# A change to a kernel

A Trainium2 kernel in raw Bass. Each change is traced through the code before it is run; then its result is given, and at the end why.

## The inputs

The reference program's inputs, by name, type and shape:

~~~text
L0_attn_u: float32 [1, 1024, 256]
L0_attn_in_proj_w: float32 [1288, 256]
L0_attn_out_proj_w: float32 [256, 512]
L0_attn_D: float32 [8]
L0_attn_dt_bias: float32 [8]
L0_attn_A_log: float32 [8]
L0_attn_bnorm_w: float32 [128]
L0_attn_cnorm_w: float32 [128]
L0_attn_ln_w: float32 [256]
L0_attn_ln_b: float32 [256]
L0_ffn_gate_w: float32 [64, 256]
L0_ffn_wg: float32 [64, 256, 96]
L0_ffn_wu: float32 [64, 256, 96]
L0_ffn_wd: float32 [64, 96, 256]
L0_c: float32 [1, 256]
L0_wmod: float32 [256, 1536]
L1_attn_wq_comp: float32 [256, 64]
L1_attn_wq_up: float32 [64, 2048]
L1_attn_wk: float32 [256, 128]
L1_attn_wv: float32 [256, 128]
L1_attn_q_norm_w: float32 [128]
L1_attn_k_norm_w: float32 [128]
L1_attn_sink_logit: float32 [16]
L1_attn_out_w1: float32 [4, 512, 256]
L1_attn_out_w2: float32 [1024, 256]
L1_ffn_gate_W_packed: int32 [2048, 128]
L1_ffn_gate_scales: float32 [2048, 8]
L1_ffn_up_W_packed: int32 [2048, 128]
L1_ffn_up_scales: float32 [2048, 8]
L1_ffn_down_W_packed: int32 [256, 1024]
L1_ffn_down_scales: float32 [256, 64]
L1_c: float32 [1, 256]
L1_wmod: float32 [256, 1536]
~~~

## The kernel

This version passes the check below. Parts that the changes do not touch are left out, as marked.

~~~python
import numpy as np
import concourse.bass as bass
from concourse import mybir
from contextlib import ExitStack
ARENA = 53100
def adaln_two_layers(nc, x_in, w_in, w_out, gate_w, wgu, wd, wmod, ccol, cols, rows, sinks, rope, consts,
                     wqc, wqup, wkv, w1, w2, gpk, upk, dpk, gsc, usc, dsc, out):
    f32, bf16, i16, i32, u32, f16 = (mybir.dt.float32, mybir.dt.bfloat16, mybir.dt.int16, mybir.dt.int32,
                                     mybir.dt.uint32, mybir.dt.float16)
    ALU = mybir.AluOpType
    ACT = mybir.ActivationFunctionType
    AX = mybir.AxisListType.X
    P = 128
    T = x_in.shape[0] // P
    DM = x_in.shape[1]
    KC = DM // P
    DI, H, HD, N = 512, 8, 64, 128
    E, CAP, TOPK, FI = 64, 64, 8, 96
    NOWHERE = 8192.0
    SLOTS = E * CAP
    xin = nc.dram_tensor("expert_in", (SLOTS, DM), f32, kind="Internal").ap()
    yex = nc.dram_tensor("expert_out", (SLOTS, DM), f32, kind="Internal").ap()
    ctx = ExitStack()
    with ctx:
        def sem(name):
            return ctx.enter_context(nc.semaphore(name))
        with nc.sbuf_tensor("arena", [P, ARENA], f32) as arena:
            pass
        bank = [ctx.enter_context(nc.psum_tensor(f"bank{i}", [P, 512], f32)) for i in range(8)]
        def at(offset, *dims, parts=P):
            n = int(np.prod(dims))
            assert offset + n <= ARENA, (offset, dims)
            v = arena[0:parts, offset:offset + n]
            if len(dims) == 2:
                v = v.rearrange("p (a b) -> p a b", b=dims[1])
            elif len(dims) == 3:
                v = v.rearrange("p (a b c) -> p a b c", b=dims[1], c=dims[2])
            return v
        def over(v, n):
            return v.unsqueeze(2).to_broadcast([v.shape[0], v.shape[1], n])
        def under(v, n):
            return v.unsqueeze(1).to_broadcast([v.shape[0], n, v.shape[1]])
# ... lines 43 to 46 left out
        ident, tri, tri_strict, mask_ssd, mask_first, mask_win = (con[:, i, :] for i in range(6))
# ... lines 48 to 56 left out
        eps5, eps6, one_c = at(small + 44, 1), at(small + 45, 1), at(small + 46, 1)
# ... lines 58 to 68 left out
        rope_s = at(10048, T, 64)
# ... lines 70 to 98 left out
        XB = X0 + 5120
# ... lines 100 to 109 left out
        un_ready, rowsT_mm, rowsT_ready = sem("un_ready"), sem("rowsT_mm"), sem("rowsT_ready")
# ... lines 111 to 119 left out
        NS = 13
        PAIR = 4 * KC * FI + 2 * DM
# ... lines 122 to 124 left out
        NX = 4
# ... lines 126 to 131 left out
        NG = E // 4
# ... lines 133 to 154 left out
        MLP = 2048
        NT = MLP // P
        wg_s, wu_s = at(B0, 2, MLP), at(B0 + 4096, 2, MLP)
        wdn_s = at(B0 + 8192, NT, DM)
        QC = 512
# ... lines 160 to 163 left out
        NQ = 3 * MLP // QC
        NEARLY, PACE = 1, 1.5
        DEC_LOADS = [sum((48 if m >= 8 else 32) for m in range(n % 2, n + 1, 2)) for n in range(NQ)]
        NH, QD, WIN = 16, 64, 64
        PR = NH // 2
# ... lines 169 to 171 left out
        qk = at(D0, NH + 1, P)
        kT = at(D0 + 2176, WIN + T * P)
        Vw = [at(D0 + 3264 + 128 * i, P) for i in range(4)]
        PT = at(D0 + 3776, PR, P)
        wqup_s = at(X0, NH * P, parts=QD)
        hT = at(X0 + 2048, KC, WIN + T * P)
        tmp = at(X0 + 4224, NH + 1, P)
        qT = at(X0 + 6400, 2, NH, WIN)
        Pb = [at(X0 + 8448, PR, P), at(2048 + 4 * DM, PR, P)]
        aT = [at(X0 + 9472, NH, P), at(A0 + 8192, NH, P)]
        qcT = at(A1 + 1024, P, parts=QD)
        sm = small + 660
        ssq, rq = at(sm, NH + 1), at(sm + 20, NH + 1)
        st1, mv1, rs1 = at(sm + 40, 6), at(sm + 48, 2), at(sm + 50, 1)
        st4, mv4, rs4 = at(sm + 104, 6), at(sm + 112, 2), at(sm + 114, 1)
        mx, es, den = ([at(sm + 56 + 8 * i + 24 * b, PR) for b in range(2)] for i in range(3))
        pk_loaded = [sem(f"pk_loaded{i}") for i in range(2)]
        dec_done = sem("dec_done")
        pads = sem("pads")
        mom_ready, mom_rstd, ha_ready, qcT_mm, qcT_ready, kv_mm, k_copied, v_ready = map(
            sem, ["mom_ready", "mom_rstd", "ha_ready", "qcT_mm", "qcT_ready", "kv_mm", "k_copied", "v_ready"])
        q_mm, q_copied, sq_ready, ssq_ready, rq_ready, qn_ready, rope_dve, rope_pool = map(
            sem, ["q_mm", "q_copied", "sq_ready", "ssq_ready", "rq_ready", "qn_ready", "rope_dve", "rope_pool"])
        qT_mm, qT_ready, s_mm, mx_ready, p_ready, pn_ready, PT_mm, PT_ready, av_mm, av_ready = map(
            sem, ["qT_mm", "qT_ready", "s_mm", "mx_ready", "p_ready", "pn_ready", "PT_mm", "PT_ready", "av_mm", "av_ready"])
        sq_pool, w12_mm, w12_ready, out_mm, mom4_ready, mom4_rstd = map(
            sem, ["sq_pool", "w12_mm", "w12_ready", "out_mm", "mom4_ready", "mom4_rstd"])
# ... lines 199 to 207 left out
        gap = ctx.enter_context(nc.sbuf_tensor("gap", [P, A0], f32))
        for n, (start, name) in enumerate(places):
            end = places[n + 1][0] if n + 1 < len(places) else ARENA
            v = ctx.enter_context(nc.sbuf_tensor(f"{name or 'gap'}_{n}", [P, end - start], f32r if name else f32))
            if name:
                split.append((start, end, v))
        def rounded(v):
            last = v.offset + sum(step * (count - 1) for step, count in list(v.ap)[1:])
            start, end, tensor = next(a for a in split if a[0] <= v.offset and last < a[1])
            return bass.AP(tensor, v.offset - start, [[end - start, P]] + [list(d) for d in list(v.ap)[1:]])
# ... lines 218 to 244 left out
            def load_pair(q, sp=sp):
                i = q % NS
                if q >= NS:
                    sp.wait_ge(down_mm, (q - NS) // 2 + 1)
                sp.dma_start(wgu_s[i].rearrange("p a b -> p (a b)"), wgu[q]).then_inc(w_loaded[i], 16)
                sp.dma_start(wd_s[i].rearrange("p a b -> p (a b)"), wd[q]).then_inc(w_loaded[i], 16)
# ... lines 251 to 292 left out
        def _(pool):
# ... lines 294 to 302 left out
            def by_head(v):
                return v.rearrange("p (a b) -> p a b", b=HD)
# ... lines 305 to 309 left out
            for t in range(T - 1):
                pool.tensor_tensor(by_head(xdec[t]), by_head(xs[:, t, :]), over(dec[:, t, :], HD), ALU.mult).then_inc(xdec_ready, 1)
            pool.wait_ge(mod_rest_ready, 1)
            pool.wait_ge(ld_wout, 16)
            pool.tensor_tensor(w_out_s, w_out_s, under(mod[0][:, 2, :], 4), ALU.mult).then_inc(wout_ready, 1)
            pool.wait_ge(un_ready, T)
            for t in range(T):
                pool.tensor_tensor(h[:, t, :], h[:, t, :], mod[0][:, 2, :], ALU.mult).then_inc(pool_chain, 1)
                pool.wait_ge(pool_chain, t + 1)
                pool.tensor_tensor(x[:, t, :], x[:, t, :], h[:, t, :], ALU.add).then_inc(xh_ready, 1)
            pool.wait_ge(xin_zeroed, 16)
            for t in range(T):
# ... lines 322 to 325 left out
            def load_rows(g):
                if g >= NX:
                    pool.wait_ge(xgT_mm, g - NX + 1)
                pool.dma_start(xg[g % NX], xin[4 * CAP * g:4 * CAP * (g + 1), :].rearrange("(q p) c -> p q c", p=P))\
                    .then_inc(xg_loaded[g % NX], 16)
            pool.wait_ge(scattered, 16 * T * TOPK)
            for g in range(NX):
                load_rows(g)
# ... lines 334 to 339 left out
            for i in range(3):
                pool.wait_ge(ob_stored[i], 16 * len(range(i, NG, 3)))
            pool.wait_ge(down_mm, NG)
            def gather(t):
                if t >= 2:
                    pool.wait_ge(x2_ready, t - 1)
                for k in range(TOPK):
                    pool.indirect_dma_start(gath[t % 2][:, k, :], None, yex, bass.IndirectOffsetOnAxis(gather8[:, t, k:k + 1], 0),
                                            bounds_check=SLOTS - 1, oob_is_err=False).then_inc(gathered[t % 2], 16)
            pool.memset(kT[:, 0:WIN], 0.0).then_inc(pads, 1)
            pool.memset(hT[:, :, 0:WIN], 0.0).then_inc(pads, 1)
            gather(0)
            gather(1)
            for t in range(T):
                pool.wait_ge(q_copied, 4 * t + 2)
                if t >= 1:
                    pool.wait_ge(rope_dve, 2 * t)
                pool.tensor_tensor(tmp[:, 0:NH // 2, :], qk[:, 0:NH // 2, :], qk[:, 0:NH // 2, :], ALU.mult).then_inc(sq_pool, 1)
                if t == 0:
                    gather(2)
                pool.wait_ge(qn_ready, t + 1)
                pool.tensor_tensor(tmp[:, :, 64:96], qk[:, :, 0:32], under(rope_s[:, t, 32:64], NH + 1), ALU.mult).then_inc(rope_pool, 1)
                if t + 3 < T:
                    gather(t + 3)
            for i in range(NT):
# ... lines 365 to 371 left out
        def _(act):
            chained = [0]
            def link(ins):
                chained[0] += 1
                ins.then_inc(act_chain, 1)
                act.wait_ge(act_chain, chained[0])
            def rsqrt(o, i, scale, eps, done):
                link(act.activation(o, i, ACT.Ln, bias=eps, scale=scale))
                act.activation(o, o, ACT.Exp, scale=-0.5).then_inc(done, 1)
            act.preload_act_table_set("natural_log_exp_and_others")
            act.wait_ge(ld_c_w12, 16)
            act.activation(silu_t, ccol_s, ACT.Exp, scale=-1.0).then_inc(exp_c, 1)
            def copy_mod(n):
                act.wait_ge(mod_mm, n + 1)
                act.activation(at(4096 + 512 * n, 512), bank[4 + n % 2][:, :], ACT.Copy).then_inc(mod_copied, 1)
            act.wait_ge(pool_consts, 4)
            act.wait_ge(var_ready, 1)
# ... lines 389 to 426 left out
            def decay_matrices(t):
                act.wait_ge(csrow_mm, t + 1)
                if t >= 2:
                    act.wait_ge(Yd_mm, t - 1)
                for i in range(H):
                    ins = act.activation(Lm[:, t % 2, i * P:(i + 1) * P], bank[i // 4][:, (i % 4) * P:(i % 4 + 1) * P],
                                         ACT.Exp, bias=ncs[:, t, i:i + 1])
                ins.then_inc(L_ready, 1)
# ... lines 435 to 475 left out
            def copy_rows(g):
                act.wait_ge(xgT_mm, g + 1)
                if g >= 2:
                    act.wait_ge(gu_mm, g - 1)
                by_chunk = lambda v: v.rearrange("p (q j) c -> p j q c", j=KC)
                for j in range(KC):
                    act.activation(by_chunk(xgT[g % 2])[:, j], by_chunk(bank[g % 2].rearrange("p (a b) -> p a b", b=P))[:, j], ACT.Identity,
                                   scale=h2_cols[:, KC + j:KC + j + 1], bias=h2_cols[:, j:j + 1]).then_inc(xgT_ready, 1)
            def copy_hidden(g):
                act.wait_ge(hidT_mm, g + 1)
                if g >= 2:
                    act.wait_ge(down_mm, g - 1)
                act.activation(hidT[g % 2], bank[4 + g % 2][0:FI, 0:2 * P], ACT.Copy).then_inc(hidT_ready, 1)
            def copy_out(g):
                act.wait_ge(down_mm, g + 1)
                if g >= 3:
                    act.wait_ge(ob_stored[g % 3], 16 * (g // 3))
                act.activation(ob[g % 3].rearrange("p a b -> p (a b)"), bank[6 + g % 2][:, :], ACT.Copy).then_inc(ob_ready, 1)
            copy_rows(0)
            for g in range(NG + 1):
# ... lines 496 to 509 left out
            for q in range(NH // 2):
                act.wait_ge(w12_mm, q + 1)
                act.activation(w12_s[:, 2 * q:2 * q + 2, :].rearrange("p a b -> p (a b)"), bank[q % 4][:, :], ACT.Copy).then_inc(w12_ready, 1)
            def exp_block(b, half):
                if half == 0:
                    act.wait_ge(mx_ready, b + 1)
                    if b >= 2:
                        act.wait_ge(PT_mm, b - 1)
                for i in range(4 * half, 4 * half + 4):
                    act.activation(Pb[b % 2][:, i, :], bank[2 * (b % 2) + i // 4][:, (i % 4) * P:(i % 4 + 1) * P], ACT.Exp,
                                   bias=mx[b % 2][:, i:i + 1], accum_out=den[b % 2][:, i:i + 1])
                if half == 1:
                    act.activation(es[b % 2], es[b % 2], ACT.Exp).then_inc(p_ready, 1)
            def rows_T(t):
                act.wait_ge(rowsT_mm, 2 * T + t + 1)
                act.activation(hT[:, :, WIN + t * P:WIN + (t + 1) * P], bank[6][:, 0:DM].rearrange("p (a b) -> p a b", b=P),
                               ACT.Copy).then_inc(rowsT_ready, 1)
                act.wait_ge(qcT_mm, t + 1)
                act.activation(qcT, bank[7][0:QD, 0:P], ACT.Copy).then_inc(qcT_ready, 1)
            def copy_probs_T(b):
                act.wait_ge(PT_mm, b + 1)
                if b >= 1:
                    act.wait_ge(av_mm, b)
                for i in range(2):
                    src = bank[6 + i]
                    act.activation(PT[:, 4 * i:4 * i + 4, :].rearrange("p a b -> p (a b)"), src[:, :], ACT.Copy).then_inc(PT_ready, 1)
            def copy_attended(b):
                act.wait_ge(av_mm, b + 1)
                if b % 2 == 0 and b >= 4:
                    act.wait_ge(out_mm, b // 2 - 1)
                for i in range(2):
                    src = bank[(1, 5, 2, 3)[2 * (b % 2) + i]]
                    act.activation(aT[b // 2 % 2][:, 8 * i:8 * i + 8, 64 * (b % 2):64 * (b % 2) + 64],
                                   src[:, :].rearrange("p (a b) -> p a b", b=64), ACT.Copy).then_inc(av_ready, 1)
            act.wait_ge(mom_ready, 1)
            rsqrt(rs1, mv1[:, 1:2], 1.0, eps5, mom_rstd)
            rows_T(0)
            for s in range(-1, T + 1):
                nxt, done = s + 1, s - 2
                if 0 <= s < T:
                    exp_block(2 * s, 0)
                    exp_block(2 * s, 1)
                if nxt < T:
                    for i in range(4):
                        act.wait_ge(q_mm, 4 * nxt + i + 1)
                        if nxt >= 1 and i == 0:
                            act.wait_ge(qT_mm, 5 * nxt)
                        act.activation(qk[:, 4 * i:4 * i + 4, :].rearrange("p a b -> p (a b)"), bank[6 + i % 2][:, :],
                                       ACT.Copy).then_inc(q_copied, 1)
                    act.wait_ge(kv_mm, nxt + 1)
                    act.activation(qk[:, NH, :], bank[5][:, 0:P], ACT.Copy).then_inc(k_copied, 1)
                    if nxt >= 2:
                        act.wait_ge(av_mm, 2 * s)
                    act.activation(Vw[(2 * nxt + 1) % 4], bank[5][:, P:2 * P], ACT.Copy)
                    act.activation(Vw[(2 * nxt) % 4], bank[5][:, 2 * P:3 * P], ACT.Copy).then_inc(v_ready, 1)
                    act.wait_ge(k_copied, nxt + 1)
                    if nxt >= 1:
                        act.wait_ge(rope_dve, 2 * nxt)
                    act.activation(tmp[:, NH // 2:, :], qk[:, NH // 2:, :], ACT.Square).then_inc(sq_ready, 1)
                if s == -1:
                    act.wait_ge(mom_ready, 2)
                    rsqrt(rs1, mv1[:, 1:2], 1.0, eps5, mom_rstd)
                if 0 <= s < T:
                    copy_probs_T(2 * s)
                    exp_block(2 * s + 1, 0)
                if nxt < T:
                    act.wait_ge(ssq_ready, nxt + 1)
                    rsqrt(rq, ssq, 1.0 / P, eps6, rq_ready)
                if 0 <= s < T:
                    exp_block(2 * s + 1, 1)
                if done >= 0:
                    act.wait_ge(h4T_mm, done + 1)
                    act.activation(hT[:, :, WIN + done * P:WIN + (done + 1) * P], bank[0][:, 0:DM].rearrange("p (a b) -> p a b", b=P),
                                   ACT.Copy).then_inc(h4T_ready, 1)
                if 0 <= s < T:
                    copy_attended(2 * s)
                    copy_probs_T(2 * s + 1)
                    copy_attended(2 * s + 1)
                if nxt < T:
                    for i in range(4):
                        act.wait_ge(qT_mm, 5 * nxt + i + 1)
                        if nxt >= 1:
                            act.wait_ge(s_mm, 2 * nxt)
                        act.activation(qT[:, :, 4 * i:4 * i + 4, :].rearrange("p s a b -> p a s b"),
                                       bank[(0, 1, 5, 6)[i]][:, :].rearrange("p (a s b) -> p a s b", a=4, s=2), ACT.Copy).then_inc(qT_ready, 1)
                    act.wait_ge(qT_mm, 5 * nxt + 5)
                    act.activation(kT[:, WIN + nxt * P:WIN + (nxt + 1) * P], bank[7][:, 0:P], ACT.Copy, scale=wqk).then_inc(qT_ready, 1)
                if s + 2 < T:
                    rows_T(s + 2)
                if s + 3 < T:
                    act.wait_ge(mom_ready, s + 4)
                    rsqrt(rs1, mv1[:, 1:2], 1.0, eps5, mom_rstd)
                if 1 <= s <= T:
# ... lines 603 to 606 left out
            for n in range(2 * NT):
# ... lines 608 to 611 left out
                if n == 1:
                    act.wait_ge(h4T_mm, T)
                    act.activation(hT[:, :, WIN + (T - 1) * P:WIN + T * P], bank[4][:, 0:DM].rearrange("p (a b) -> p a b", b=P),
                                   ACT.Copy).then_inc(h4T_ready, 1)
        @block.vector
        def _(dve):
            chained = [0]
            def link(ins):
                chained[0] += 1
                ins.then_inc(dve_chain, 1)
                dve.wait_ge(dve_chain, chained[0])
            def moments(src, t, dst):
                link(dve.bn_stats(stats[:, t, :], src))
                return dve.bn_aggr(dst[:, t, :], stats[:, t, :])
            def normed(dst, src, t, m, r):
                return dve.tensor_scalar(dst, src, m[:, t, 0:1], r[:, t:t + 1], ALU.subtract, ALU.mult)
# ... lines 628 to 675 left out
            def bc_norms(t):
                dve.tensor_scalar(bn[:, t, :], bc[:, t, 0:N], rbc[:, 2 * t:2 * t + 1], None, ALU.mult).then_inc(bcn_ready, 1)
                dve.tensor_scalar(bc[:, t, N:2 * N], bc[:, t, N:2 * N], rbc[:, 2 * t + 1:2 * t + 2], None,
                                  ALU.mult).then_inc(bcn_ready, 1)
# ... lines 680 to 694 left out
            def make_M(t):
                M = Lm[:, t % 2, :].rearrange("p (a b) -> p a b", b=P)
                dve.wait_ge(L_ready, t + 1)
                dve.wait_ge(G_mm, t + 1)
                dve.tensor_tensor(M, M, under(bank[2][:, 0:P], H), ALU.mult).then_inc(M_ready, 1)
            def state_after(s):
                dve.wait_ge(st_mm, s + 1)
                new = state[:, (s + 1) % 2, :]
                if s == 0:
                    dve.tensor_copy(new, bank[5][:, :]).then_inc(state_ready, 1)
                else:
                    link(dve.tensor_tensor(hd(new), hd(state[:, s % 2, :]), over(etot[:, s, :], HD), ALU.mult))
                    dve.tensor_tensor(new, new, bank[5][:, :], ALU.add).then_inc(state_ready, 1)
            def less_maximum(t):
                logit = bank[6][:, 2 * P:2 * P + E]
                dve.wait_ge(logits_mm, t + 1)
                link(dve.tensor_reduce(rmax[:, t:t + 1], logit, AX, ALU.max))
                dve.tensor_scalar(prob[:, t, :], logit, rmax[:, t:t + 1], None, ALU.subtract).then_inc(lmax_ready, 1)
            def choose(t):
                dve.wait_ge(exp_ready, t + 1)
                link(dve.max(top8[:, t, :], prob[:, t, :]))
                link(dve.match_replace(rest, top8[:, t, :], prob[:, t, :], -1.0))
                if t >= 1:
                    dve.tensor_tensor(run_b[:, t, :], run_b[:, t - 1, :], mask_b[:, t - 1, :], ALU.add)
                dve.tensor_scalar(mask_b[:, t, :], rest, 0.0, None, ALU.is_lt).then_inc(mask_ready, 1)
            def place_rows(t):
                dve.wait_ge(pos_mm, t + 1)
                dve.wait_ge(mask_ready, t + 1)
                place = bank[5][:, 0:E]
                dve.scalar_tensor_tensor(wvalid[:, t, :], place, float(CAP), mask_b[:, t, :], ALU.is_lt, ALU.mult)
                dve.tensor_tensor(slotv[:, t, :], rows_s[:, 24:88], place, ALU.subtract).then_inc(place_read, 1)
                dve.wait_ge(place_read, t + 1)
                link(dve.tensor_tensor(slotv[:, t, :], slotv[:, t, :], wvalid[:, t, :], ALU.mult))
                link(dve.max(slot8[:, t, :], slotv[:, t, :]))
                dve.tensor_scalar(scatter8[:, t, :], slot8[:, t, :], -1.0, NOWHERE, ALU.mult, ALU.add).then_inc(slots_ready, 1)
# ... lines 730 to 816 left out
            def combine(t):
                dve.wait_ge(gathered[t % 2], 16 * TOPK * (t // 2 + 1))
                g = gath[t % 2]
                link(dve.tensor_scalar(g[:, 0, :], g[:, 0, :], w8[:, t, 0:1], None, ALU.mult))
                for k in range(1, TOPK):
                    link(dve.scalar_tensor_tensor(g[:, 0, :], g[:, k, :], w8[:, t, k:k + 1], g[:, 0, :], ALU.mult, ALU.add))
                link(dve.tensor_tensor(g[:, 1, :], g[:, 0, :], mod[0][:, 5, :], ALU.mult))
                dve.tensor_tensor(x[:, t, :], x[:, t, :], g[:, 1, :], ALU.add).then_inc(x2_ready, 1)
                dve.wait_ge(x2_ready, t + 1)
            def shift_scale(dst, t, m, mean_var, rs):
                link(dve.tensor_scalar(dst, x[:, t, :], mean_var[:, 0:1], rs, ALU.subtract, ALU.mult))
                link(dve.tensor_tensor(dst, dst, mod[1][:, m + 1, :], ALU.mult))
                return dve.tensor_tensor(dst, dst, mod[1][:, m, :], ALU.add)
            def combine_moments(t):
                combine(t)
                link(dve.bn_stats(st1, x[:, t, :]))
                dve.bn_aggr(mv1, st1).then_inc(mom_ready, 1)
            def norm_a(t):
                dve.wait_ge(mom_rstd, t + 1)
                if t >= 2:
                    dve.wait_ge(rowsT_mm, 2 * T + t - 1)
                shift_scale(h[:, t % 2, :], t, 0, mv1, rs1).then_inc(ha_ready, 1)
            def residual(t):
                dve.wait_ge(out_mm, t + 1)
                link(dve.tensor_tensor(tmp2, bank[4][:, 0:DM], mod[1][:, 2, :], ALU.mult))
                link(dve.tensor_tensor(x[:, t, :], x[:, t, :], tmp2, ALU.add))
                link(dve.bn_stats(st4, x[:, t, :]))
                dve.bn_aggr(mv4, st4).then_inc(mom4_ready, 1)
            def norm_4(t):
                dve.wait_ge(mom4_rstd, t + 1)
                if t >= 2:
                    dve.wait_ge(h4T_mm, t - 1)
                shift_scale(h[:, 2 + t % 2, :], t, 3, mv4, rs4).then_inc(h4_ready, 1)
            def maxima(b):
                m, e = mx[b % 2], es[b % 2]
                dve.wait_ge(s_mm, b + 1)
                for i in range(2):
                    ins = dve.tensor_reduce(m[:, 4 * i:4 * i + 4], bank[2 * (b % 2) + i][:, :].rearrange("p (a b) -> p a b", b=P), AX, ALU.max)
                link(ins)
                link(dve.tensor_tensor(m, m, sinks_s, ALU.max))
                link(dve.tensor_scalar(m, m, -1.0, None, ALU.mult))
                dve.tensor_tensor(e, sinks_s, m, ALU.add).then_inc(mx_ready, 1)
            def over_sums(b):
                d = den[b % 2]
                dve.wait_ge(p_ready, b + 1)
                link(dve.tensor_tensor(d, d, es[b % 2], ALU.add))
                link(dve.reciprocal(d, d))
                dve.tensor_tensor(Pb[b % 2], Pb[b % 2], over(d, P), ALU.mult).then_inc(pn_ready, 1)
            def high(dst, src):
                return dve.tensor_copy(rounded(dst), src)
            def split_rows(t, n):
                dve.wait_ge(h4T_ready, t + n)
                dst = h4_hi[t // 4][:, :, (t % 4) * P:(t % 4 + n) * P]
                src = hT[:, :, WIN + t * P:WIN + (t + n) * P]
                link(high(dst, src))
                for j in range(KC):
                    dve.tensor_tensor(rounded(src[:, j]), src[:, j], rounded(dst[:, j]), ALU.subtract).then_inc(h4_split, n)
            def weights_high(i):
                cols = slice(i * P, (i + 1) * P)
                high(gu_hi[i][:, 0], wg_s[:, :, cols])
                high(gu_hi[i][:, 1], wu_s[:, :, cols])
                high(dn_hi[i], wdn_s[:, i, :]).then_inc(w_hi_ready, 1)
            combine_moments(0)
            norm_a(0)
            for s in range(-1, T + 1):
                nxt, done = s + 1, s - 2
                if 0 <= s < T:
                    maxima(2 * s)
                    maxima(2 * s + 1)
                    over_sums(2 * s)
                if s == -1:
                    combine_moments(1)
                elif s + 2 < T:
                    norm_a(s + 2)
                if done >= 0:
                    norm_4(done)
                if nxt < T:
                    dve.wait_ge(sq_pool, nxt + 1)
                    dve.tensor_reduce(ssq[:, 0:NH // 2], tmp[:, 0:NH // 2, :], AX, ALU.add)
                    dve.wait_ge(sq_ready, nxt + 1)
                    dve.tensor_reduce(ssq[:, NH // 2:], tmp[:, NH // 2:, :], AX, ALU.add).then_inc(ssq_ready, 1)
                    dve.wait_ge(rq_ready, nxt + 1)
                    dve.tensor_tensor(qk, qk, over(rq, P), ALU.mult).then_inc(qn_ready, 1)
                if 0 <= s < T:
                    over_sums(2 * s + 1)
                if nxt < T:
                    dve.wait_ge(qn_ready, nxt + 1)
                    cos, sin = under(rope_s[:, nxt, 0:32], NH + 1), under(rope_s[:, nxt, 32:64], NH + 1)
                    dve.tensor_tensor(tmp[:, :, 0:32], qk[:, :, 0:32], cos, ALU.mult)
                    dve.tensor_tensor(tmp[:, :, 32:64], qk[:, :, 32:64], sin, ALU.mult)
                    dve.tensor_tensor(tmp[:, :, 96:128], qk[:, :, 32:64], cos, ALU.mult).then_inc(rope_dve, 1)
                    dve.wait_ge(rope_dve, 2 * nxt + 1)
                    dve.wait_ge(rope_pool, nxt + 1)
                    dve.tensor_tensor(qk[:, :, 0:32], tmp[:, :, 0:32], tmp[:, :, 32:64], ALU.subtract)
                    dve.tensor_tensor(qk[:, :, 32:64], tmp[:, :, 64:96], tmp[:, :, 96:128], ALU.add).then_inc(rope_dve, 1)
                if s == -1:
                    norm_a(1)
                if 0 <= s - 2 < 4:
                    split_rows(s - 2, 1)
                if s + 3 < T:
                    combine_moments(s + 3)
# ... lines 918 to 923 left out
            for n in range(2 * NT):
# ... lines 925 to 934 left out
                if n % NT == NT - 1:
                    half = n // NT
                    dve.wait_ge(dn_mm, n + 1)
                    for i in range(4):
# ... lines 939 to 941 left out
                        link(dve.tensor_tensor(tmp2, bank[6 + i // 2][:, (i % 2) * DM:(i % 2 + 1) * DM], mod[1][:, 5, :], ALU.mult))
                        dve.tensor_tensor(x[:, t, :], x[:, t, :], tmp2, ALU.add).then_inc(fin_ready, 1)
        @block.tensor
        def _(pe):
            def mm(o, lhsT, rhs, start=True, stop=True, **kw):
                return pe.matmul(o, lhsT, rhs, start=start, stop=stop, **kw)
            def modulation(n):
                if n >= 2:
                    pe.wait_ge(mod_copied, n - 1)
                for j in range(KC):
                    ins = mm(bank[4 + n % 2][:, :], scb[:, 2 * (n // 3) + j, :], wmod_s[:, n // 3, j, (n % 3) * 512:(n % 3 + 1) * 512],
                             start=j == 0, stop=j == KC - 1)
                ins.then_inc(mod_mm, 1)
            def project(t, o, lo, hi, done):
                for j in range(KC):
                    ins = mm(o[:, 0:hi - lo], uT[:, j, t * P:(t + 1) * P], w_in_s[:, j, lo:hi], start=j == 0, stop=j == KC - 1)
                ins.then_inc(done, 1)
# ... lines 959 to 995 left out
            def cs_rows(t):
                if t >= 1:
                    pe.wait_ge(L_ready, t)
                for i in range(H):
                    mm(bank[i // 4][:, (i % 4) * P:(i % 4 + 1) * P], dA[:, t, i:i + 1].to_broadcast([P, P]), tri,
                       start=i % 4 == 0, stop=False, skip_group_check=True)
                for i in range(2):
                    ins = mm(bank[i][:, :], ident_b, mask_ssd_b, start=False, stop=True, skip_group_check=True)
                ins.then_inc(csrow_mm, 1)
# ... lines 1005 to 1097 left out
            def rows_T(g):
                pe.wait_ge(xg_loaded[g % NX], 16 * (g // NX + 1))
                if g >= 2:
                    pe.wait_ge(xgT_ready, 2 * (g - 1))
                for q in range(2):
                    for j in range(KC):
                        ins = pe.transpose(bank[g % 2][:, (2 * q + j) * P:(2 * q + j + 1) * P], xg[g % NX][:, q, j * P:(j + 1) * P], ident)
                ins.then_inc(xgT_mm, 1)
# ... lines 1106 to 1118 left out
            def hidden_T(g):
                pe.wait_ge(hid_ready, g + 1)
                if g >= 2:
                    pe.wait_ge(hidT_ready, g - 1)
                for i in range(2):
                    ins = pe.transpose(bank[4 + g % 2][0:FI, i * P:(i + 1) * P], hid[g % 2][:, i, :], ident)
                ins.then_inc(hidT_mm, 1)
            def down(g):
                pe.wait_ge(hidT_ready, g + 1)
                if g >= 2:
                    pe.wait_ge(ob_ready, g - 1)
                for i in range(2):
                    for e in range(2):
                        ins = mm(bank[6 + g % 2][64 * e:64 * e + CAP, i * DM:(i + 1) * DM],
                                 hidT[g % 2][:, i * P + 64 * e:i * P + 64 * e + CAP], wd_s[(2 * g + i) % NS][:, e, :])
                ins.then_inc(down_mm, 1)
# ... lines 1135 to 1146 left out
            def scores(b):
                keys = kT[:, 64 * b:64 * b + P]
                for i in range(2):
                    o = bank[2 * (b % 2) + i]
                    mm(o[:, :], ident_b, mask_first_b if b == 0 else mask_win_b, start=True, stop=False, skip_group_check=True)
                    for j in range(4):
                        p = 4 * i + j
                        ins = mm(o[:, j * P:(j + 1) * P], qT[:, b % 2, 2 * p:2 * p + 2, :].rearrange("p a b -> p (a b)"), keys,
                                 start=False, stop=True, skip_group_check=True)
                ins.then_inc(s_mm, 1)
            def probs_T(b):
                pe.wait_ge(pn_ready, b + 1)
                for i in range(PR):
                    o = bank[6 + i // 4]
                    ins = pe.transpose(o[:, (i % 4) * P:(i % 4 + 1) * P], Pb[b % 2][:, i, :], ident)
                ins.then_inc(PT_mm, 1)
            def attend(b):
                pe.wait_ge(PT_ready, 2 * b + 2)
                for i in range(2):
                    ins = mm(bank[(1, 5, 2, 3)[2 * (b % 2) + i]][:, :], Vw[b % 4], PT[:, 4 * i:4 * i + 4, :])
                ins.then_inc(av_mm, 1)
            def mlp_rows_T(t, o):
                pe.wait_ge(h4_ready, t + 1)
                pair = h[:, 2 + t % 2, :].rearrange("p (k two) -> p two k", two=2)
                for j in range(2):
                    ins = pe.transpose(o[:, j * P:(j + 1) * P], pair[:, j, :], ident)
                ins.then_inc(h4T_mm, 1)
# ... lines 1174 to 1184 left out
            def states_T(t):
                pe.wait_ge(ha_ready, t + 1)
                if t >= 1:
                    pe.wait_ge(qT_ready, 5 * t - 1)
                for j in range(KC):
                    ins = pe.transpose(bank[6][:, j * P:(j + 1) * P], h[:, t % 2, j * P:(j + 1) * P], ident)
                ins.then_inc(rowsT_mm, 1)
            def queries_narrow(t):
                pe.wait_ge(rowsT_ready, 4 * T + t + 1)
                if t >= 1:
                    pe.wait_ge(qT_ready, 5 * t)
                    pe.wait_ge(q_mm, 4 * t)
                for j in range(KC):
                    ins = mm(bank[7][0:QD, 0:P], wqc_s[:, j, :], hT[:, j, WIN + t * P:WIN + (t + 1) * P], start=j == 0, stop=j == KC - 1)
                ins.then_inc(qcT_mm, 1)
            def queries(t, i):
                pe.wait_ge(qcT_ready, t + 1)
                if i >= 2:
                    pe.wait_ge(q_copied, 4 * t + i - 1)
                mm(bank[6 + i % 2][:, :], qcT, wqup_s[:, i * 512:(i + 1) * 512]).then_inc(q_mm, 1)
            def project_out(t, heads):
                for i in heads:
                    ins = mm(bank[4][:, 0:DM], aT[t % 2][:, i, :], w12_s[:, i, :], start=i == 0, stop=i == NH - 1, skip_group_check=True)
                if i == NH - 1:
                    ins.then_inc(out_mm, 1)
# ... lines 1210 to 1214 left out
            for s in range(-1, T + 1):
# ... lines 1216 to 1219 left out
                    scores(2 * s + 1)
                if nxt < T:
                    now = slice(WIN + nxt * P, WIN + (nxt + 1) * P)
                    queries(nxt, 0)
                    queries(nxt, 1)
                    if nxt >= 1:
                        pe.wait_ge(qT_ready, 5 * nxt)
                    for j in range(KC):
                        mm(bank[5][:, 0:2 * P], hT[:, j, now], wkv_s[:, j, :], start=j == 0, stop=j == KC - 1)
                    for j in range(KC):
                        ins = mm(bank[5][:, 2 * P:3 * P], hT[:, j, nxt * P:(nxt + 1) * P], wkv_s[:, j, P:2 * P], start=j == 0, stop=j == KC - 1)
                    ins.then_inc(kv_mm, 1)
                    queries(nxt, 2)
                    queries(nxt, 3)
                if 0 <= s < T:
                    if nxt < T:
                        pe.wait_ge(q_copied, 4 * (nxt + 1))
                    probs_T(2 * s)
                if last >= 0:
                    pe.wait_ge(av_ready, 4 * s)
                    if done >= 0:
                        pe.wait_ge(mom4_ready, done + 1)
                    project_out(last, range(0, 5))
                if 0 <= s < T:
                    pe.wait_ge(v_ready, min(nxt + 1, T))
                    pe.wait_ge(p_ready, 2 * s + 1)
                    attend(2 * s)
                if done >= 0:
                    mlp_rows_T(done, bank[0])
                if last >= 0:
                    project_out(last, range(5, 11))
                if 0 <= s < T:
                    pe.wait_ge(PT_ready, 4 * s + 2)
                    probs_T(2 * s + 1)
                if last >= 0:
                    project_out(last, range(11, 13))
                if 0 <= s < T:
                    attend(2 * s + 1)
                if nxt < T:
                    pe.wait_ge(rope_dve, 2 * nxt + 2)
                    pe.wait_ge(q_copied, 4 * (nxt + 1))
                    pe.wait_ge(v_ready, nxt + 1)
                    if done >= 0:
                        pe.wait_ge(h4T_ready, done + 1)
                    if s >= 0:
                        pe.wait_ge(PT_ready, 4 * s + 4)
                        pe.wait_ge(av_ready, 4 * s + 2)
                    for i in range(4):
                        for j in range(4):
                            ins = pe.transpose(bank[(0, 1, 5, 6)[i]][:, j * P:(j + 1) * P], qk[:, 4 * i + j, :], ident)
                        ins.then_inc(qT_mm, 1)
                    pe.transpose(bank[7][:, 0:P], qk[:, NH, :], ident).then_inc(qT_mm, 1)
                if last >= 0:
                    project_out(last, range(13, NH))
                if s + 2 < T:
                    states_T(s + 2)
                    queries_narrow(s + 2)
                if nxt < T:
                    pe.wait_ge(qT_ready, 5 * (nxt + 1))
                    scores(2 * nxt)
            pe.wait_ge(dec_done, NQ)
            pe.wait_ge(h4T_ready, T - 1)
            def mlp_down(n):
                half, i = n // NT, n % NT
                pe.wait_ge(it_ready, n + 1)
                if i == 0 and half == 1:
                    pe.wait_ge(fin_ready, 4)
                for j in range(4):
                    hi, lo = (v[n % 3][:, j * P:(j + 1) * P] for v in (it_hi, it))
                    for k, (l, r) in enumerate(((hi, dn_hi[i]), (hi, wdn_s[:, i, :]), (lo, dn_hi[i]))):
                        ins = mm(bank[6 + j // 2][:, (j % 2) * DM:(j % 2 + 1) * DM], rounded(l), rounded(r),
                                 start=i == 0 and j % 2 == 0 and k == 0, stop=i == NT - 1 and k == 2, skip_group_check=True)
                ins.then_inc(dn_mm, 1)
# ... lines 1293 to 1314 left out
def _layout(i):
    import numpy as np
    i = {k: np.asarray(v) for k, v in i.items()}
    P = 128
# ... lines 1319 to 1359 left out
def kernel(**inputs):
    import concourse.bacc as _bacc
    from concourse import mybir as _mybir
    from concourse.bass_utils import run_bass_kernel_spmd as _run
    nc = _bacc.Bacc("TRN2", target_bir_lowering=False, num_devices=1)
    arrays = {f"in_{n}": a for n, a in _layout(inputs).items()}
    args = [nc.dram_tensor(n, a.shape, _mybir.dt.from_np(a.dtype), kind="ExternalInput").ap() for n, a in arrays.items()]
    args.append(nc.dram_tensor("out_0", (1024, 256), _mybir.dt.float32, kind="ExternalOutput").ap())
    adaln_two_layers(nc, *args)
    r = _run(nc, [arrays], core_ids=[0])
    return r.results[0]["out_0"].reshape(1, 1024, 256)
~~~

## The check

Each version is built for the chip and then run in the instruction-level simulator with its race detector on. The run must end, and the outputs must be finite and agree with the reference within bounds. A version can fail by a data race, a semaphore race, a deadlock, NaN or inf, wrong values, a read of memory that it has not written, or a refusal by the build. The simulator fills memory that was never written with NaN and refuses most reads of bytes that still belong to an earlier tile. The race detector takes semaphore waits and drains, with what follows from them, as order. Queue order serves between TensorE's matmuls and transposes, except in the row-tile case below; on another engine it does not order a compute instruction's write after an earlier compute instruction's read, whatever the distance. It also counts as data races, when nothing orders them, two engines on one PSUM bank and 32-partition quadrant, reads included; two matmuls from different row tiles of one tiling mode into one bank and quadrant; and two Pool instructions in which different Q7 cores both read or both write the same 16 partitions, the cores being counted from each operand's start partition. A wait on an engine's compute instruction covers its earlier compute instructions. Most reads of SBUF or PSUM bytes last written under another tensor's name are refused, padding included.

## Change 1, to the kernel above

~~~diff
--- before.py
+++ after.py
@@ -181,7 +181,9 @@
         aT = [at(X0 + 9472, NH, P), at(A0 + 8192, NH, P)]
         qcT = at(A1 + 1024, P, parts=QD)
         sm = small + 660
-        ssq, rq = at(sm, NH + 1), at(sm + 20, NH + 1)
+        ssq, rq = at(sm, NH), at(sm + 20, NH)
+        rx = at(sm + 116, 2, PR)
+        ssk, rk = at(sm + 132, 1), at(sm + 133, 1)
         st1, mv1, rs1 = at(sm + 40, 6), at(sm + 48, 2), at(sm + 50, 1)
         st4, mv4, rs4 = at(sm + 104, 6), at(sm + 112, 2), at(sm + 114, 1)
         mx, es, den = ([at(sm + 56 + 8 * i + 24 * b, PR) for b in range(2)] for i in range(3))
@@ -190,8 +192,8 @@
         pads = sem("pads")
         mom_ready, mom_rstd, ha_ready, qcT_mm, qcT_ready, kv_mm, k_copied, v_ready = map(
             sem, ["mom_ready", "mom_rstd", "ha_ready", "qcT_mm", "qcT_ready", "kv_mm", "k_copied", "v_ready"])
-        q_mm, q_copied, sq_ready, ssq_ready, rq_ready, qn_ready, rope_dve, rope_pool = map(
-            sem, ["q_mm", "q_copied", "sq_ready", "ssq_ready", "rq_ready", "qn_ready", "rope_dve", "rope_pool"])
+        q_mm, q_copied, sq_ready, ssq_ready, rq_ready, rx_mm, rx_ready, rope_dve, rope_pool = map(
+            sem, ["q_mm", "q_copied", "sq_ready", "ssq_ready", "rq_ready", "rx_mm", "rx_ready", "rope_dve", "rope_pool"])
         qT_mm, qT_ready, s_mm, mx_ready, p_ready, pn_ready, PT_mm, PT_ready, av_mm, av_ready = map(
             sem, ["qT_mm", "qT_ready", "s_mm", "mx_ready", "p_ready", "pn_ready", "PT_mm", "PT_ready", "av_mm", "av_ready"])
         sq_pool, w12_mm, w12_ready, out_mm, mom4_ready, mom4_rstd = map(
@@ -340,25 +342,27 @@
             for i in range(3):
                 pool.wait_ge(ob_stored[i], 16 * len(range(i, NG, 3)))
             pool.wait_ge(down_mm, NG)
-            def gather(t):
+            def gather(t, ks=range(TOPK)):
                 if t >= 2:
                     pool.wait_ge(x2_ready, t - 1)
-                for k in range(TOPK):
+                for k in ks:
                     pool.indirect_dma_start(gath[t % 2][:, k, :], None, yex, bass.IndirectOffsetOnAxis(gather8[:, t, k:k + 1], 0),
                                             bounds_check=SLOTS - 1, oob_is_err=False).then_inc(gathered[t % 2], 16)
             pool.memset(kT[:, 0:WIN], 0.0).then_inc(pads, 1)
             pool.memset(hT[:, :, 0:WIN], 0.0).then_inc(pads, 1)
             gather(0)
             gather(1)
+            gather(2, range(0, 4))
             for t in range(T):
-                pool.wait_ge(q_copied, 4 * t + 2)
+                pool.wait_ge(q_copied, 4 * t + 4)
+                pool.wait_ge(k_copied, t + 1)
                 if t >= 1:
-                    pool.wait_ge(rope_dve, 2 * t)
+                    pool.wait_ge(ssq_ready, t)
+                pool.tensor_tensor(tmp[:, :, 64:96], qk[:, :, 0:32], under(rope_s[:, t, 32:64], NH + 1), ALU.mult).then_inc(rope_pool, 1)
+                pool.wait_ge(rope_dve, 2 * t + 2)
                 pool.tensor_tensor(tmp[:, 0:NH // 2, :], qk[:, 0:NH // 2, :], qk[:, 0:NH // 2, :], ALU.mult).then_inc(sq_pool, 1)
                 if t == 0:
-                    gather(2)
-                pool.wait_ge(qn_ready, t + 1)
-                pool.tensor_tensor(tmp[:, :, 64:96], qk[:, :, 0:32], under(rope_s[:, t, 32:64], NH + 1), ALU.mult).then_inc(rope_pool, 1)
+                    gather(2, range(4, TOPK))
                 if t + 3 < T:
                     gather(t + 3)
             for i in range(NT):
@@ -517,7 +521,7 @@
                         act.wait_ge(PT_mm, b - 1)
                 for i in range(4 * half, 4 * half + 4):
                     act.activation(Pb[b % 2][:, i, :], bank[2 * (b % 2) + i // 4][:, (i % 4) * P:(i % 4 + 1) * P], ACT.Exp,
-                                   bias=mx[b % 2][:, i:i + 1], accum_out=den[b % 2][:, i:i + 1])
+                                   scale=rx[:, b % 2, i:i + 1], bias=mx[b % 2][:, i:i + 1], accum_out=den[b % 2][:, i:i + 1])
                 if half == 1:
                     act.activation(es[b % 2], es[b % 2], ACT.Exp).then_inc(p_ready, 1)
             def rows_T(t):
@@ -550,32 +554,25 @@
                     exp_block(2 * s, 0)
                     exp_block(2 * s, 1)
                 if nxt < T:
-                    for i in range(4):
-                        act.wait_ge(q_mm, 4 * nxt + i + 1)
-                        if nxt >= 1 and i == 0:
-                            act.wait_ge(qT_mm, 5 * nxt)
-                        act.activation(qk[:, 4 * i:4 * i + 4, :].rearrange("p a b -> p (a b)"), bank[6 + i % 2][:, :],
-                                       ACT.Copy).then_inc(q_copied, 1)
                     act.wait_ge(kv_mm, nxt + 1)
-                    act.activation(qk[:, NH, :], bank[5][:, 0:P], ACT.Copy).then_inc(k_copied, 1)
+                    if nxt >= 1:
+                        act.wait_ge(qT_mm, 5 * nxt)
+                        act.wait_ge(sq_pool, nxt)
+                    link(act.activation(qk[:, NH, :], bank[5][:, 0:P], ACT.Square, accum_out=ssk))
+                    link(act.activation(rk, ssk, ACT.Ln, bias=eps6, scale=1.0 / P))
+                    link(act.activation(rk, rk, ACT.Exp, scale=-0.5))
+                    act.activation(qk[:, NH, :], bank[5][:, 0:P], ACT.Copy, scale=rk).then_inc(k_copied, 1)
                     if nxt >= 2:
                         act.wait_ge(av_mm, 2 * s)
                     act.activation(Vw[(2 * nxt + 1) % 4], bank[5][:, P:2 * P], ACT.Copy)
                     act.activation(Vw[(2 * nxt) % 4], bank[5][:, 2 * P:3 * P], ACT.Copy).then_inc(v_ready, 1)
-                    act.wait_ge(k_copied, nxt + 1)
-                    if nxt >= 1:
-                        act.wait_ge(rope_dve, 2 * nxt)
-                    act.activation(tmp[:, NH // 2:, :], qk[:, NH // 2:, :], ACT.Square).then_inc(sq_ready, 1)
-                if s == -1:
-                    act.wait_ge(mom_ready, 2)
-                    rsqrt(rs1, mv1[:, 1:2], 1.0, eps5, mom_rstd)
+                    for i in range(4):
+                        act.wait_ge(q_mm, 4 * nxt + i + 1)
+                        act.activation(qk[:, 4 * i:4 * i + 4, :].rearrange("p a b -> p (a b)"), bank[6 + i % 2][:, :],
+                                       ACT.Copy).then_inc(q_copied, 1)
                 if 0 <= s < T:
                     copy_probs_T(2 * s)
                     exp_block(2 * s + 1, 0)
-                if nxt < T:
-                    act.wait_ge(ssq_ready, nxt + 1)
-                    rsqrt(rq, ssq, 1.0 / P, eps6, rq_ready)
-                if 0 <= s < T:
                     exp_block(2 * s + 1, 1)
                 if done >= 0:
                     act.wait_ge(h4T_mm, done + 1)
@@ -583,8 +580,6 @@
                                    ACT.Copy).then_inc(h4T_ready, 1)
                 if 0 <= s < T:
                     copy_attended(2 * s)
-                    copy_probs_T(2 * s + 1)
-                    copy_attended(2 * s + 1)
                 if nxt < T:
                     for i in range(4):
                         act.wait_ge(qT_mm, 5 * nxt + i + 1)
@@ -594,6 +589,21 @@
                                        bank[(0, 1, 5, 6)[i]][:, :].rearrange("p (a s b) -> p a s b", a=4, s=2), ACT.Copy).then_inc(qT_ready, 1)
                     act.wait_ge(qT_mm, 5 * nxt + 5)
                     act.activation(kT[:, WIN + nxt * P:WIN + (nxt + 1) * P], bank[7][:, 0:P], ACT.Copy, scale=wqk).then_inc(qT_ready, 1)
+                    act.wait_ge(rope_dve, 2 * nxt + 2)
+                    act.activation(tmp[:, NH // 2:NH, :], qk[:, NH // 2:NH, :], ACT.Square).then_inc(sq_ready, 1)
+                if 0 <= s < T:
+                    copy_probs_T(2 * s + 1)
+                if s == -1:
+                    act.wait_ge(mom_ready, 2)
+                    rsqrt(rs1, mv1[:, 1:2], 1.0, eps5, mom_rstd)
+                if nxt < T:
+                    act.wait_ge(ssq_ready, nxt + 1)
+                    rsqrt(rq, ssq, 1.0 / P, eps6, rq_ready)
+                if 0 <= s < T:
+                    copy_attended(2 * s + 1)
+                if nxt < T:
+                    act.wait_ge(rx_mm, nxt + 1)
+                    act.activation(rx.rearrange("p a b -> p (a b)"), bank[7][:, P:P + 2 * PR], ACT.Copy).then_inc(rx_ready, 1)
                 if s + 2 < T:
                     rows_T(s + 2)
                 if s + 3 < T:
@@ -853,6 +863,8 @@
                 for i in range(2):
                     ins = dve.tensor_reduce(m[:, 4 * i:4 * i + 4], bank[2 * (b % 2) + i][:, :].rearrange("p (a b) -> p a b", b=P), AX, ALU.max)
                 link(ins)
+                dve.wait_ge(rx_ready, b // 2 + 1)
+                link(dve.tensor_tensor(m, m, rx[:, b % 2, :], ALU.mult))
                 link(dve.tensor_tensor(m, m, sinks_s, ALU.max))
                 link(dve.tensor_scalar(m, m, -1.0, None, ALU.mult))
                 dve.tensor_tensor(e, sinks_s, m, ALU.add).then_inc(mx_ready, 1)
@@ -884,23 +896,11 @@
                     maxima(2 * s)
                     maxima(2 * s + 1)
                     over_sums(2 * s)
-                if s == -1:
-                    combine_moments(1)
-                elif s + 2 < T:
-                    norm_a(s + 2)
                 if done >= 0:
                     norm_4(done)
                 if nxt < T:
-                    dve.wait_ge(sq_pool, nxt + 1)
-                    dve.tensor_reduce(ssq[:, 0:NH // 2], tmp[:, 0:NH // 2, :], AX, ALU.add)
-                    dve.wait_ge(sq_ready, nxt + 1)
-                    dve.tensor_reduce(ssq[:, NH // 2:], tmp[:, NH // 2:, :], AX, ALU.add).then_inc(ssq_ready, 1)
-                    dve.wait_ge(rq_ready, nxt + 1)
-                    dve.tensor_tensor(qk, qk, over(rq, P), ALU.mult).then_inc(qn_ready, 1)
-                if 0 <= s < T:
-                    over_sums(2 * s + 1)
-                if nxt < T:
-                    dve.wait_ge(qn_ready, nxt + 1)
+                    dve.wait_ge(q_copied, 4 * nxt + 4)
+                    dve.wait_ge(k_copied, nxt + 1)
                     cos, sin = under(rope_s[:, nxt, 0:32], NH + 1), under(rope_s[:, nxt, 32:64], NH + 1)
                     dve.tensor_tensor(tmp[:, :, 0:32], qk[:, :, 0:32], cos, ALU.mult)
                     dve.tensor_tensor(tmp[:, :, 32:64], qk[:, :, 32:64], sin, ALU.mult)
@@ -909,8 +909,18 @@
                     dve.wait_ge(rope_pool, nxt + 1)
                     dve.tensor_tensor(qk[:, :, 0:32], tmp[:, :, 0:32], tmp[:, :, 32:64], ALU.subtract)
                     dve.tensor_tensor(qk[:, :, 32:64], tmp[:, :, 64:96], tmp[:, :, 96:128], ALU.add).then_inc(rope_dve, 1)
+                if 0 <= s < T:
+                    over_sums(2 * s + 1)
                 if s == -1:
+                    combine_moments(1)
                     norm_a(1)
+                elif s + 2 < T:
+                    norm_a(s + 2)
+                if nxt < T:
+                    dve.wait_ge(sq_pool, nxt + 1)
+                    dve.tensor_reduce(ssq[:, 0:NH // 2], tmp[:, 0:NH // 2, :], AX, ALU.add)
+                    dve.wait_ge(sq_ready, nxt + 1)
+                    dve.tensor_reduce(ssq[:, NH // 2:], tmp[:, NH // 2:NH, :], AX, ALU.add).then_inc(ssq_ready, 1)
                 if 0 <= s - 2 < 4:
                     split_rows(s - 2, 1)
                 if s + 3 < T:
@@ -1220,17 +1230,16 @@
                     scores(2 * s + 1)
                 if nxt < T:
                     now = slice(WIN + nxt * P, WIN + (nxt + 1) * P)
-                    queries(nxt, 0)
-                    queries(nxt, 1)
                     if nxt >= 1:
                         pe.wait_ge(qT_ready, 5 * nxt)
+                    pe.wait_ge(rowsT_ready, 4 * T + nxt + 1)
                     for j in range(KC):
                         mm(bank[5][:, 0:2 * P], hT[:, j, now], wkv_s[:, j, :], start=j == 0, stop=j == KC - 1)
                     for j in range(KC):
                         ins = mm(bank[5][:, 2 * P:3 * P], hT[:, j, nxt * P:(nxt + 1) * P], wkv_s[:, j, P:2 * P], start=j == 0, stop=j == KC - 1)
                     ins.then_inc(kv_mm, 1)
-                    queries(nxt, 2)
-                    queries(nxt, 3)
+                    for i in range(4):
+                        queries(nxt, i)
                 if 0 <= s < T:
                     if nxt < T:
                         pe.wait_ge(q_copied, 4 * (nxt + 1))
@@ -1248,13 +1257,6 @@
                     mlp_rows_T(done, bank[0])
                 if last >= 0:
                     project_out(last, range(5, 11))
-                if 0 <= s < T:
-                    pe.wait_ge(PT_ready, 4 * s + 2)
-                    probs_T(2 * s + 1)
-                if last >= 0:
-                    project_out(last, range(11, 13))
-                if 0 <= s < T:
-                    attend(2 * s + 1)
                 if nxt < T:
                     pe.wait_ge(rope_dve, 2 * nxt + 2)
                     pe.wait_ge(q_copied, 4 * (nxt + 1))
@@ -1262,7 +1264,7 @@
                     if done >= 0:
                         pe.wait_ge(h4T_ready, done + 1)
                     if s >= 0:
-                        pe.wait_ge(PT_ready, 4 * s + 4)
+                        pe.wait_ge(PT_ready, 4 * s + 2)
                         pe.wait_ge(av_ready, 4 * s + 2)
                     for i in range(4):
                         for j in range(4):
@@ -1270,13 +1272,31 @@
                         ins.then_inc(qT_mm, 1)
                     pe.transpose(bank[7][:, 0:P], qk[:, NH, :], ident).then_inc(qT_mm, 1)
                 if last >= 0:
+                    project_out(last, range(11, 13))
+                if nxt < T:
+                    pe.wait_ge(qT_ready, 5 * (nxt + 1))
+                if 0 <= s < T:
+                    pe.wait_ge(PT_ready, 4 * s + 2)
+                    probs_T(2 * s + 1)
+                if nxt < T:
+                    scores(2 * nxt)
+                if 0 <= s < T:
+                    pe.wait_ge(p_ready, 2 * s + 2)
+                    attend(2 * s + 1)
+                if last >= 0:
                     project_out(last, range(13, NH))
+                if nxt < T:
+                    pe.wait_ge(rq_ready, nxt + 1)
+                    if s >= 0:
+                        pe.wait_ge(PT_ready, 4 * s + 4)
+                    for i in range(2):
+                        for par in range(2):
+                            ins = mm(bank[7][64 * par:64 * par + 64, P + PR * i:P + PR * (i + 1)], ident[:, 64 * i:64 * i + 64], rq[:, par:NH:2])
+                    ins.then_inc(rx_mm, 1)
                 if s + 2 < T:
                     states_T(s + 2)
+                    pe.wait_ge(rx_ready, nxt + 1)
                     queries_narrow(s + 2)
-                if nxt < T:
-                    pe.wait_ge(qT_ready, 5 * (nxt + 1))
-                    scores(2 * nxt)
             pe.wait_ge(dec_done, NQ)
             pe.wait_ge(h4T_ready, T - 1)
             def mlp_down(n):
~~~

### Trace

1. Hunks in order.
 - Arena: `ssq, rq` shrink to 16 columns; `rx` takes `sm+116..131`, `ssk` and `rk` take `sm+132`, `sm+133`.
 - Semaphores: `qn_ready` goes; `rx_mm`, `rx_ready` come.
 - Pool: `gather` is split for tile 2; the rope product now precedes the square.
 - `exp_block` gets `scale=rx`.
 - ACT: k is normalised alone through bank 5; q copies, `Square`, rq, odd block copies are reordered; rx is copied from bank 7 columns 128..143.
 - DVE: `maxima` multiplies by `rx`; the qk scaling is gone; sums move after the rope.
 - PE: kv precedes queries; `probs_T(2s+1)`, `attend(2s+1)`, `scores(2nxt)` move; four small matmuls write bank 7.

2. Space. Old names end at `rs4`, `sm+114`; `mx, es, den` end at 56+16+24+8 = 104. New names start at 116 and touch none of the printed ones. What lies at `small+776..793` is in left-out lines and cannot be decided here.

3. Does the tile algebra hold? Rope is a rotation, so the sum of squares after it equals that before, and a per-row scale commutes with it. `scores` rows are (head parity, token in half), with `qT[:, b%2, 2p:2p+2, :]`. The rx matmul for (i, par) gives out[64par+m, i·8+p] = rq[64i+m, 2p+par]. This is exactly head 2p+par, token 64i+m. `rx[:, b%2, i]` then scales both the maximum and the exponent input, and rx is positive, so maximum and scale commute. The mask is scaled too; its value is left out.

4. Are the rx matmuls legal? K=128, M=64, N=8, output at partition 0 or 64, as in `down`. All use the full row range, so no two row tiles meet. Each starts with a clear of bits, and the Trainium skill's PSUM page says that clears bits, not data; nothing there accumulates, so earlier columns survive.

5. Pool, t=0. `gather(2, range(0, 4))` waits `x2_ready` 1. Combine 0 had already passed `gathered[0]` at 128, so the extra 64 cannot satisfy its wait early. Combine 2 waits 256, reached only with the second half. Pool then waits `q_copied` 4 and `k_copied` 1, writes tmp[64:96], waits `rope_dve` 2, and squares. The two gathers cannot block the rope: combine(0) precedes the DVE loop.

6. Pool, t≥1. `pool.wait_ge(ssq_ready, t)` covers DVE's sums and its rope reads, and, through `sq_ready`, ACT's square writes. The next write of tmp is ordered. Pool's read of qk is followed by ACT's overwrite after `act.wait_ge(sq_pool, nxt)`.

7. ACT on k. `Square` into `qk[:, NH]` with `accum_out=ssk`, `Ln`, `Exp`, each under `link`, then `Copy` with `scale=rk`: each dependency has a semaphore wait. The overwrite of qk follows `qT_mm` 5·nxt. Could ACT's own earlier `Square` read of qk[8:16] be unordered with its next write? `sq_ready` → DVE → `ssq_ready`, which ACT waits before rq, joins them.

8. DVE writes tmp at the rope in trip s after reading it in the sums of trip s-1. Queue order does not serve. The chain is `ssq_ready` → rq → `rx_mm` → `rx_ready`, and `maxima(2s)` waits `rx_ready` s+1. Ordered. `rx` itself: ACT's scale reads precede its next write through `p_ready`, `pn_ready`, `PT_mm`; DVE's reads through `mx_ready`. ACT's read after its own write goes through `rx_ready` and `mx_ready`.

9. First trip, s=-1, for a cycle. PE does kv, queries; ACT copies k, v, q; DVE and Pool rope; PE transposes; ACT copies qT, squares, waits `mom_ready` 2. DVE reaches `combine_moments(1)` right after the rope, then `norm_a(1)` waits `mom_rstd` 2, given by ACT. DVE sums, `ssq_ready` 1, ACT rq, PE rx, ACT rx, then `rows_T(1)` meets `states_T(1)`. `combine_moments(2)` needs gather 2, whose second half Pool issued after its square. No cycle.

10. Middle trip, s=2, nxt=3. PE `scores(5)`, kv, queries, `probs_T(4)`, `attend(4)`, then transposes wait `PT_ready` 10 and `av_ready` 10: given by `copy_probs_T(4)` and `copy_attended(4)`, both before the qT copies on ACT. ACT's qT copy waits `s_mm` 6, already met. `probs_T(5)` waits `pn_ready` 6, from `over_sums(5)`, after the rope on DVE and before its wait on `sq_ready`. `attend(5)` waits `p_ready` 6 and `PT_ready` 12; ACT reaches `copy_attended(5)` after `ssq_ready`, which needs only Pool and the earlier `Square`. This terminates.

11. Banks. 0 and 1: `scores(2nxt)` comes after `qT_ready` 5(nxt+1). 6 and 7: `probs_T(2s+1)` after the same wait; rx after `PT_ready` 4s+4; `queries_narrow` after `rx_ready`. At s=T-2 that last wait is absent, but the next bank 7 write, `probs_T(2T-2)`, follows `pn_ready`, hence `rx_ready` T through `maxima`.

12. Banks 2 and 3. `attend(2s+1)` is copied by ACT now after the qT copies, so `qT_ready` no longer covers that read before the next `scores(2s+3)`. For s ≤ T-3, `pe.wait_ge(rx_ready, nxt + 1)` covers it, since the rx copy follows `copy_attended` on ACT. At s=T-2 no printed wait does. Lines 1216 to 1219, directly before that `scores`, are left out; whether they wait on `av_ready` cannot be read here.

13. Last trip, s=T-1: `probs_T`, `attend(2T-1)` with `p_ready` 2T, no rx and no transposes; counts match. `Vw` reuse waits `av_mm` 2s, which the previous trip completes.

14. Weighing. Order, counts and algebra close on the printed lines. The riskiest new access is the rx copy and its readers, closed by `rx_ready` in `maxima` and before `queries_narrow`. The residual doubts are the last `scores` into banks 2 and 3, resting on unseen lines, and the columns above `small+775`. The forecast is a pass, with a data race as the alternative.

Verdict before the run: it passes the check (chance of passing: 66 in 100).

### Result

The version passed the check. It also gave the right result on a Trainium2 chip.

## Why change 1 passed

A near version deadlocked:

~~~text
DeadlockException: Deadlock detected!
simulate(): machine quiescent with 46 timeline(s) still parked — deadlock:
  core 0 I-1816: parked on SemWait { wait: SyncWait { sync_type: semaphore, id: 244, ant_name: Some("h4T_mm"), wait_mode: sem_ge_imm, wait_value: Some(1), wait_reg: None }, receive_overhead_ns: 8 }
  core 0 I-210: parked on SemWait { wait: SyncWait { sync_type: semaphore, id: 250, ant_name: Some("fin_ready"), wait_mode: sem_ge_imm, wait_value: Some(1), wait_reg: None }, receive_overhead_ns: 0 }
[cut]
~~~

From that version to this one:

~~~diff
--- before.py
+++ after.py
@@ -897,4 +897,6 @@
                     maxima(2 * s + 1)
                     over_sums(2 * s)
+                if done >= 0:
+                    norm_4(done)
                 if nxt < T:
                     dve.wait_ge(q_copied, 4 * nxt + 4)
@@ -920,6 +922,4 @@
                     dve.wait_ge(sq_ready, nxt + 1)
                     dve.tensor_reduce(ssq[:, NH // 2:], tmp[:, NH // 2:NH, :], AX, ALU.add).then_inc(ssq_ready, 1)
-                if done >= 0:
-                    norm_4(done)
                 if 0 <= s - 2 < 4:
                     split_rows(s - 2, 1)
~~~

The easiest place to break was the trip s=2, nxt=3, done=0, the first with `done >= 0`. The change puts ACT's `Square` after the qT copies, hence after `act.wait_ge(h4T_mm, done + 1)`, and puts DVE's sums, which wait `sq_ready` 4, late in the trip.

`h4T_mm` 1 comes from PE's `mlp_rows_T(0)`, which waits `h4_ready` 1, given only by DVE's `norm_4(0)`. Here `norm_4(done)` precedes the rope and the sums, so that chain ends before DVE waits on `sq_ready`.

In the near version `norm_4(done)` follows the sums. DVE waits for `sq_ready` 4, ACT for `h4T_mm` 1 ahead of that `Square`, PE for `h4_ready` 1: a cycle. The message shows a wait on `h4T_mm` with value 1, likely ACT's. The `fin_ready` wait is likely downstream. The rule comes from the code: each engine meets its waits in program order, so a producer must not stand behind a wait that depends on it.

Values survive because rotation keeps the sum of squares, and `rx` carries each row's scale into maximum and exponent.

The trace in hindsight. The forecast was right. Step 10 ran the deciding trip with correct counts, but left out `norm_4(0)`, `mlp_rows_T(0)` and `h4T_mm` 1, so its termination claim was not earned there. Its words "which needs only Pool and the earlier `Square`" are false: `ssq_ready` 4 also needs DVE to pass `norm_4(0)` (`mom4_rstd` 1), `over_sums(5)` (`p_ready` 6) and `norm_a(4)` (`mom_rstd` 5). Step 13 calls s=T-1 the last trip; that is the last one with blocks, and the loop runs on to s=T, which no step traces. 

Steps 2, 3 and 12 rested partly on left-out lines: columns from `small+776`, the mask value, and the last `scores` into banks 2 and 3. The simulator pass settles these for the check; the chip run gave a right result too.

To carry over. When a reduction and the activation feeding it move later in a software-pipelined loop, list every wait that now stands before the activation, follow each one's chain of producers through all engines, and check that no producer in it stands behind the reduction on the reduction's engine.
